# A change to a kernel

A Trainium2 kernel in Tile. Each change is traced through the code before it is run; then its result is given, and at the end why.

## The kernel

This version passes the check below. Parts that the changes do not touch are left out, as marked.

~~~python
import math
from contextlib import ExitStack
import concourse.bass as bass
import concourse.tile as tile
from concourse import bass_isa, mybir
from concourse._compat import with_exitstack
from concourse.masks import make_identity
FP = mybir.dt.float32
U32 = mybir.dt.uint32
I32 = mybir.dt.int32
AF = mybir.ActivationFunctionType
ALU = mybir.AluOpType
AX = mybir.AxisListType
P = 128
NEG = -1e30
LOWEST = -3e38
STAGES = ("landmark", "local", "causal", "experts")
def bc(ap, shape):
    return ap.to_broadcast(shape)
class Net:
    def __init__(self, tc, ctx, x, out):
        self.tc, self.nc, self.out = tc, tc.nc, out
        nc = self.nc
        self.NT = x.shape[0] * x.shape[1] // P
        self.B = x.shape[0]
        self.turn = 0
        self.const = ctx.enter_context(tc.tile_pool(name="const", bufs=1))
        self.small = ctx.enter_context(tc.tile_pool(name="small", bufs=4))
        self.big = ctx.enter_context(tc.tile_pool(name="big", bufs=2, space=bass.MemoryType.PSUM))
        self.one = ctx.enter_context(tc.tile_pool(name="one", bufs=4, space=bass.MemoryType.PSUM))
        self.x = self.const.tile([P, self.NT, P], FP, name="x")
        xt = x.flatten_outer_dims().rearrange("(t p) c -> p t c", p=P)
        for b in range(self.B):
            eng = nc.sync if b % 2 == 0 else nc.scalar
            eng.dma_start(out=self.x[:, 2 * b : 2 * b + 2, :], in_=xt[:, 2 * b : 2 * b + 2, :])
        self.ident = self.const.tile([P, P], FP, name="ident")
        make_identity(nc, self.ident)
        self.eps = self.const.tile([P, 1], FP, name="eps")
        nc.gpsimd.memset(self.eps, 1e-5)
    def psum2(self):
        return self.big.tile([P, 2, 512], FP, tag="big", name="ps2")
    def psum1(self):
        return self.one.tile([P, 512], FP, tag="one", name="ps1")
    def evac(self, out, in_):
        self.turn += 1
        if self.turn % 2:
            self.nc.scalar.copy(out, in_)
        else:
            self.nc.vector.tensor_copy(out, in_)
    def transpose(self, out, in_):
        n = in_.shape[0]
        self.nc.tensor.transpose(out, in_, self.ident[:n, :n])
    def load(self, pool, name, ap, shape, eng=None):
        t = pool.tile(shape, FP, name=name)
        (eng or self.nc.sync).dma_start(out=t, in_=ap)
        return t
    def load_rows(self, pool, name, ap, n):
        t = pool.tile([P, n], FP, name=name)
        self.nc.gpsimd.dma_start(out=t, in_=ap.partition_broadcast(P))
        return t
    def stats(self, mv, parts):
        nc = self.nc
        st = self.small.tile([P, len(parts), 6], FP, tag="bnst", name="bnst")
        for i, part in enumerate(parts):
            nc.vector.bn_stats(st[:, i, :], part)
        nc.vector.bn_aggr(mv, st.rearrange("p a b -> p (a b)"))
    def rstd(self, pool, mv, name):
        nc = self.nc
        r = pool.tile([P, self.NT], FP, name=name)
        nc.scalar.activation(r, mv[:, :, 1], AF.Sqrt, bias=self.eps)
        nc.vector.reciprocal(r, r)
        return r
    def ln(self, pool, name):
        mv = pool.tile([P, self.NT, 2], FP, name=f"mv_{name}")
        for t in range(self.NT):
            self.stats(mv[:, t, :], [self.x[:, t, :]])
        return mv, self.rstd(pool, mv, f"rs_{name}")
    def normal(self, out, in_, mv, rs, t):
        self.nc.vector.tensor_scalar(
            out, in_, mv[:, t, 0:1], rs[:, t : t + 1], ALU.subtract, ALU.mult
        )
    def ln_transposed(self, pool, work, name):
        mv, rs = self.ln(pool, name)
        hT = pool.tile([P, self.NT * P], FP, name=f"hT_{name}")
        for t0 in range(0, self.NT, 4):
            n = min(4, self.NT - t0)
            ps = self.psum1()
            for k in range(n):
                h = work.tile([P, P], FP, tag="lnh", name="lnh")
                self.normal(h, self.x[:, t0 + k, :], mv, rs, t0 + k)
                self.transpose(ps[:, k * P : (k + 1) * P], h)
            self.evac(hT[:, t0 * P : (t0 + n) * P], ps[:, : n * P])
        return hT
    def add_ln(self, pool, o, name, last=False):
        nc = self.nc
        mv = pool.tile([P, self.NT, 2], FP, name=f"omv_{name}")
        for t in range(self.NT):
            self.stats(mv[:, t, :], [o[:, t, :]])
        rs = self.rstd(pool, mv, f"ors_{name}")
        for t in range(self.NT):
            self.normal(o[:, t, :], o[:, t, :], mv, rs, t)
            nc.gpsimd.tensor_tensor(self.x[:, t, :], self.x[:, t, :], o[:, t, :], ALU.add)
            if last and t % 2:
                yt = self.out.flatten_outer_dims().rearrange("(t p) c -> p t c", p=P)
                eng = nc.sync if t % 4 == 1 else nc.scalar
                eng.dma_start(out=yt[:, t - 1 : t + 1, :], in_=self.x[:, t - 1 : t + 1, :])
    def heads_t(self, pool, tag, w, rhs, n, scale, bias, bufs):
        nc = self.nc
        ps = self.psum2() if n > P else self.psum1()
        flat = ps.rearrange("p a b -> p (a b)") if n > P else ps
        for g in range(4):
# ... lines 112 to 114 left out
        t = pool.tile([P, 4, n], FP, tag=tag, name=tag, bufs=bufs)
# ... lines 116 to 118 left out
        else:
            nc.vector.scalar_tensor_tensor(
                t, got, scale, bc(bias.unsqueeze(2), [P, 4, n]), ALU.mult, ALU.add
            )
        return t
    def values(self, pool, hT, w, b, bias, bufs):
        nc = self.nc
        ps = self.psum1()
        va = pool.tile([P, 2, 16, 9], FP, tag="va", name="va", bufs=bufs)
        nc.gpsimd.memset(va[:, :, :, 8:9], 1.0)
        for t in range(2):
            nc.tensor.matmul(
                ps[:, t * P : (t + 1) * P],
                lhsT=hT[:, (2 * b + t) * P : (2 * b + t + 1) * P],
                rhs=w,
                start=True,
                stop=True,
            )
            got = ps[:, t * P : (t + 1) * P].rearrange("p (h d) -> p h d", d=8)
            if bias is None:
                nc.scalar.copy(va[:, t, :, 0:8], got)
            else:
                nc.vector.tensor_tensor(
                    va[:, t, :, 0:8], got, bias.rearrange("p (h d) -> p h d", d=8), ALU.add
                )
        return va
    def landmark(self, wq, bq, wk, bk, wv, bv):
        nc, tc, NT, B = self.nc, self.tc, self.NT, self.B
        SC = 1.0 / math.sqrt(math.sqrt(8.0))
        with ExitStack() as ctx:
            keep = ctx.enter_context(tc.tile_pool(name="lm_keep", bufs=1))
            work = ctx.enter_context(tc.tile_pool(name="lm_work", bufs=2))
            wqs = self.load(keep, "wqs", wq, [P, 4, P])
            wks = self.load(keep, "wks", wk, [P, 4, P], nc.scalar)
            wvs = self.load(keep, "wvs", wv, [P, P])
            bqs = self.load(keep, "bqs", bq, [P, 4])
            bks = self.load(keep, "bks", bk, [P, 4])
            bvs = self.load_rows(keep, "bvs", bv, P)
            nc.vector.tensor_scalar(bqs, bqs, SC, None, ALU.mult)
            nc.vector.tensor_scalar(bks, bks, SC, None, ALU.mult)
            eyes = {}
            for v in (7.0, 15.0, 3.25):
                eyes[v] = keep.tile([P, P], FP, name=f"eye{int(v)}")
                nc.gpsimd.tensor_scalar(eyes[v], self.ident, v, None, ALU.mult)
            hT = self.ln_transposed(keep, work, "lm")
            hlT = keep.tile([P, NT * 64], FP, name="hlT")
            pairs = hT.rearrange("c (m s) -> c m s", s=2)
            for b in range(B):
                m = slice(b * P, (b + 1) * P)
                nc.gpsimd.tensor_tensor(hlT[:, m], pairs[:, m, 0], pairs[:, m, 1], ALU.add)
            o = keep.tile([P, NT, P], FP, name="lm_o")
            def landmarks(b):
                rhs = hlT[:, b * P : (b + 1) * P]
                ql = self.heads_t(work, "ql", wqs, rhs, P, 0.5 * SC, bqs, 2)
                kl = self.heads_t(work, "kl", wks, rhs, P, 0.5 * SC, bks, 2)
                return ql, kl
            def head(i):
                return 4 * (i % 4) + i // 4
            def score(ps, lhs, rhs, r, g0, n, m0=0):
                width = rhs.shape[2]
                for g in range(g0, g0 + n):
                    for jj in range(2):
                        p0 = 32 * (2 * r + jj)
                        nc.tensor.matmul(
                            ps[:, jj, (g - g0) * width : (g - g0 + 1) * width],
                            lhsT=lhs[p0 : p0 + 8, g, m0 : m0 + P],
                            rhs=rhs[p0 : p0 + 8, g, :],
                            start=True,
                            stop=True,
                        )
            def exponentials(tag, ps, n, width, sums=None):
                nm = self.small.tile([P, 2 * n], FP, tag=f"nm{n}", name="nm")
                flat = ps.rearrange("p j c -> p (j c)").rearrange("p (i c) -> p i c", c=width)
                nc.vector.tensor_reduce(nm, flat, AX.X, ALU.max, negate=True)
                e = work.tile([P, 2 * n, width], FP, tag=tag, name=tag)
                for i in range(2 * n):
                    nc.scalar.activation(
                        e[:, i, :],
                        flat[:, i, :],
                        AF.Exp,
                        bias=nm[:, i : i + 1],
                        accum_out=None if sums is None else sums[:, i : i + 1],
                    )
                return e
            def kernel_2(ql, kl, r):
                ps = self.psum2()
                score(ps, ql, kl, r, 0, 4)
                sums = self.small.tile([P, 8], FP, tag="sums", name="sums")
                e = exponentials("e2", ps, 4, P, sums)
                nc.vector.reciprocal(sums, sums)
                return e, sums
            cs = self.psum1()
            for b in range(B):
                ql, kl = landmarks(b)
                for r in range(2):
                    e, inv = kernel_2(ql, kl, r)
                    for i in range(8):
                        at = b * 16 + r * 8 + i
                        nc.tensor.matmul(
                            cs[:, at : at + 1],
                            lhsT=e[:, i, :],
                            rhs=inv[:, i : i + 1],
                            start=True,
                            stop=True,
                        )
            cm = keep.tile([P, 1], FP, name="cm")
            nc.vector.tensor_reduce(cm, cs[:, : B * 16], AX.X, ALU.max)
            inv_c = keep.tile([P, 1], FP, name="inv_c")
            nc.gpsimd.partition_all_reduce(inv_c, cm, P, bass_isa.ReduceOp.max)
            nc.vector.reciprocal(inv_c, inv_c)
            def front(b):
                rhs = hT[:, b * 256 : (b + 1) * 256]
                qp = self.heads_t(work, "qp", wqs, rhs, 256, SC, bqs, 2)
                kp = self.heads_t(work, "kp", wks, rhs, 256, SC, bks, 2)
                ql, kl = landmarks(b)
                va = self.values(work, hT, wvs, b, bvs, 2)
                k2, k2t = [], []
                for r in range(2):
                    e, inv = kernel_2(ql, kl, r)
                    k = work.tile([P, 8, P], FP, tag="k2", name="k2", bufs=4)
                    nc.gpsimd.tensor_tensor(
                        k, e, bc(inv.unsqueeze(2), [P, 8, P]), ALU.mult
                    )
                    pt = self.psum2()
                    ptf = pt.rearrange("p j c -> p (j c)")
                    for i in range(8):
                        self.transpose(ptf[:, i * P : (i + 1) * P], k[:, i, :])
                    kt = work.tile([P, 8, P], FP, tag="k2t", name="k2t")
                    nc.scalar.copy(kt.rearrange("p i m -> p (i m)"), ptf)
                    k2.append(k)
                    k2t.append(kt)
                yps = self.psum1()
                yv = yps[:, :144].rearrange("p (i d) -> p i d", d=9)
                for r in range(2):
                    for gh in range(2):
                        ps = self.psum2()
                        score(ps, ql, kp, r, 2 * gh, 2)
                        e = exponentials("e3", ps, 2, 256)
                        pt = self.psum2()
                        ptf = pt.rearrange("p j c -> p (j c)")
                        for i in range(4):
# ... lines 260 to 262 left out
                        et = work.tile([P, 8, P], FP, tag="e3t", name="e3t")
# ... lines 264 to 272 left out
                                    stop=(c == 1),
                                )
                yinv = self.small.tile([P, 16], FP, tag="yinv", name="yinv")
                nc.vector.reciprocal(yinv, yv[:, :, 8])
                y = work.tile([P, 16, 8], FP, tag="y", name="y", bufs=3)
                nc.vector.tensor_tensor(
                    y, yv[:, :, 0:8], bc(yinv.unsqueeze(2), [P, 16, 8]), ALU.mult
                )
                return qp, kl, k2, k2t, y
            def kernel_1(qp, kl):
                e1t = {}
                for t in range(2):
                    for r in range(2):
                        ps = self.psum2()
                        score(ps, qp, kl, r, 0, 4, t * P)
                        e = exponentials("e1", ps, 4, P)
                        pt = self.psum2()
                        ptf = pt.rearrange("p j c -> p (j c)")
                        for i in range(8):
                            self.transpose(ptf[:, i * P : (i + 1) * P], e[:, i, :])
                        et = work.tile([P, 8, P], FP, tag="e1t", name="e1t", bufs=4)
                        self.evac(et.rearrange("p i m -> p (i m)"), ptf)
                        e1t[t, r] = et
                return e1t
            def iterate(k2t, y):
                A = []
                for q in range(4):
                    ps = self.psum1()
                    for k in range(4):
                        kt = k2t[q // 2][:, 4 * (q % 2) + k, :]
                        nc.tensor.matmul(
                            ps[:, k * P : (k + 1) * P], lhsT=kt, rhs=kt, start=True, stop=True
                        )
                    a = work.tile([P, 4, P], FP, tag="A", name="A", bufs=6)
                    nc.scalar.activation(
                        a.rearrange("p k m -> p (k m)"), ps, AF.Copy, scale=inv_c
                    )
                    A.append(a)
                def product(lhs, rhs):
                    ps = self.psum1()
                    for k in range(4):
                        nc.tensor.matmul(
                            ps[:, k * P : (k + 1) * P],
                            lhsT=lhs[:, k, :],
                            rhs=rhs[:, k, :],
                            start=True,
                            stop=True,
                        )
                    return ps.rearrange("p (k m) -> p k m", k=4)
                def eye(v):
                    return bc(eyes[v].unsqueeze(1), [P, 4, P])
                for it in range(6):
                    t2, C = [], []
                    for q in range(4):
                        t1 = work.tile([P, 4, P], FP, tag="t1", name="t1", bufs=4)
                        nc.gpsimd.tensor_tensor(t1, eye(7.0), A[q], ALU.subtract)
                        got = product(A[q], t1)
                        t = work.tile([P, 4, P], FP, tag="t2", name="t2", bufs=4)
                        nc.vector.scalar_tensor_tensor(
                            t, got, -1.0, eye(15.0), ALU.mult, ALU.add
                        )
                        t2.append(t)
                    for q in range(4):
                        got = product(A[q], t2[q])
                        c = work.tile([P, 4, P], FP, tag="C", name="C", bufs=5)
                        nc.vector.scalar_tensor_tensor(
                            c, got, -0.25, eye(3.25), ALU.mult, ALU.add
                        )
                        C.append(c)
                    if it < 5:
                        for q in range(4):
                            got = product(A[q], C[q])
                            A[q] = work.tile([P, 4, P], FP, tag="A", name="A", bufs=6)
                            nc.scalar.copy(A[q], got)
                    ps = self.psum1()
                    for i in range(16):
                        nc.tensor.matmul(
                            ps[:, i * 8 : (i + 1) * 8],
                            lhsT=C[i // 4][:, i % 4, :],
                            rhs=y[:, i, :],
                            start=True,
                            stop=True,
                        )
                    y = work.tile([P, 16, 8], FP, tag="y", name="y", bufs=3)
                    nc.scalar.copy(y.rearrange("p i d -> p (i d)"), ps[:, :P])
                return y
            def finish(b, k2, y, e1t):
                ps = self.psum1()
                for i in range(16):
                    nc.tensor.matmul(
                        ps[:, i * 8 : (i + 1) * 8],
                        lhsT=k2[i // 8][:, i % 8, :],
                        rhs=y[:, i, :],
                        start=True,
                        stop=True,
                    )
                u = work.tile([P, 16, 9], FP, tag="u", name="u")
                nc.gpsimd.memset(u[:, :, 8:9], 1.0)
                nc.vector.tensor_scalar(
                    u[:, :, 0:8],
                    ps[:, :P].rearrange("p (i d) -> p i d", d=8),
                    inv_c,
                    None,
                    ALU.mult,
                )
                for t in range(2):
                    ps = self.psum1()
                    for i in range(16):
                        at = head(i) * 9
                        nc.tensor.matmul(
                            ps[:, at : at + 9],
                            lhsT=e1t[t, i // 8][:, i % 8, :],
                            rhs=u[:, i, :],
                            start=True,
                            stop=True,
                        )
                    self.heads_out(o[:, 2 * b + t, :], ps)
            qp, kl, k2, k2t, y = front(0)
            for b in range(B):
                y = iterate(k2t, y)
                e1t = kernel_1(qp, kl)
                ahead = front(b + 1) if b + 1 < B else None
                finish(b, k2, y, e1t)
                if ahead:
                    qp, kl, k2, k2t, y = ahead
            self.add_ln(keep, o, "lm")
    def heads_out(self, o, ps):
        nc = self.nc
        v = ps[:, :144].rearrange("p (h d) -> p h d", d=9)
        inv = self.small.tile([P, 16], FP, tag="oinv", name="oinv")
        nc.vector.reciprocal(inv, v[:, :, 8])
        nc.vector.tensor_tensor(
            o.rearrange("p (h d) -> p h d", d=8),
            v[:, :, 0:8],
            bc(inv.unsqueeze(2), [P, 16, 8]),
            ALU.mult,
        )
    def local(self, wqkv, qs, ks, wo, lg, lb, w1, b1, w2, b2, rot):
        nc, tc, NT, B = self.nc, self.tc, self.NT, self.B
        HID = w2.shape[1]
        CH = [(c, min(P, HID - c)) for c in range(0, HID, P)]
        with ExitStack() as ctx:
            keep = ctx.enter_context(tc.tile_pool(name="lo_keep", bufs=1))
            W = []
            rots = self.load(keep, "rots", rot.rearrange("a (t p) d -> p a t d", p=P), [P, 4, 2, 64])
            ones = keep.tile([1, P], FP, name="ones")
            nc.gpsimd.memset(ones, 1.0)
            for l in range(2):
                w = {}
                w["qkv"] = self.load(keep, f"wqkv{l}", wqkv[l], [P, 1536])
                w["wo"] = self.load(
                    keep, f"wo{l}", wo[l].rearrange("(k p) c -> p k c", p=P), [P, 4, P], nc.scalar
                )
                w["w1"] = self.load(keep, f"w1{l}", w1[l], [P, 2 * HID], nc.scalar)
                w["w2"] = keep.tile([P, len(CH), P], FP, name=f"w2{l}")
                w["b1"] = keep.tile([P, 2, len(CH)], FP, name=f"b1{l}")
                for k, (c, n) in enumerate(CH):
                    nc.sync.dma_start(out=w["w2"][:n, k, :], in_=w2[l, c : c + n, :])
                    for s in range(2):
                        nc.gpsimd.dma_start(
                            out=w["b1"][:n, s, k : k + 1],
                            in_=b1[l, s * HID + c : s * HID + c + n].unsqueeze(1),
                        )
                w["b2"] = self.load(keep, f"b2{l}", b2[l].unsqueeze(0), [1, P])
                w["lg"] = self.load(keep, f"lg{l}", lg[l].unsqueeze(1), [P, 1], nc.gpsimd)
                w["lb"] = self.load(keep, f"lb{l}", lb[l].unsqueeze(1), [P, 1], nc.gpsimd)
                for s, (name, sc, mul) in enumerate((("q", qs, 8.0), ("k", ks, 1.0))):
                    row = self.load_rows(keep, f"{name}s{l}", sc[l], 64)
                    t = keep.tile([P, 2, 2, 64], FP, name=f"rot{name}{l}")
# ... lines 442 to 454 left out
            for n, shift in ((128, 0), (192, 64)):
                m = keep.tile([P, n], FP, name=f"mask{n}")
# ... lines 457 to 466 left out
            z = keep.tile([P, NT, P], FP, name="z")
            mv, rs = self.ln(keep, "lo")
            for t in range(NT):
                self.normal(z[:, t, :], self.x[:, t, :], mv, rs, t)
            for l in range(2):
                self.local_attention(z, W[l], masks)
                self.local_ffn(z, W[l], CH, ones, HID)
            self.add_ln(keep, z, "lo")
    def local_attention(self, z, w, masks):
        nc, tc, B = self.nc, self.tc, self.B
        G = 2
        with ExitStack() as ctx:
            proj = ctx.enter_context(tc.tile_pool(name="la_proj", bufs=2 * G))
            work = ctx.enter_context(tc.tile_pool(name="la_work", bufs=2))
            def project(b, ss, bb):
                ps = self.psum1()
                for t in range(2):
                    self.transpose(ps[:, t * P : (t + 1) * P], z[:, 2 * b + t, :])
                sh = work.tile([P, 257], FP, tag="sh", name="sh")
# ... lines 486 to 488 left out
                qk = proj.tile([P, 2, 2, 8, 64], FP, tag="qk", name="qk")
                va = proj.tile([P, 2, 8, 65], FP, tag="lva", name="lva")
                vp = proj.tile([64, 8, 65], FP, tag="lvp", name="lvp")
                nc.gpsimd.memset(va[:, :, :, 64:65], 1.0)
                nc.gpsimd.memset(vp[:, :, 64:65], 1.0)
                for t in range(2):
                    cols = sh[:, t * P : (t + 1) * P]
                    for s, name in enumerate("qk"):
                        ps = self.psum1()
                        nc.tensor.matmul(
                            ps, lhsT=cols, rhs=w["qkv"][:, s * 512 : (s + 1) * 512],
# ... lines 500 to 503 left out
                        sq = work.tile([P, 8, 64], FP, tag="sq", name="sq")
                        nc.scalar.activation(sq, v, AF.Square)
                        nc.vector.tensor_reduce(ss[:, bb, t, s, :], sq, AX.X, ALU.add)
                        t1 = work.tile([P, 8, 64], FP, tag="rt1", name="rt1")
# ... lines 508 to 510 left out
                        t2 = work.tile([P, 8, 64], FP, tag="rt2", name="rt2")
# ... lines 512 to 518 left out
                        nc.gpsimd.tensor_tensor(qk[:, t, s, :, :], t1, t2, ALU.add)
                    ps = self.psum1()
                    nc.tensor.matmul(
                        ps, lhsT=cols, rhs=w["qkv"][:, 1024:1536], start=True, stop=True
                    )
                    nc.scalar.copy(va[:, t, :, 0:64], ps.rearrange("p (h d) -> p h d", d=64))
                ps = self.psum1()
                nc.tensor.matmul(
                    ps[0:64, :], lhsT=sh[:, 64:128], rhs=w["qkv"][:, 1024:1536],
                    start=True, stop=True,
                )
                nc.scalar.copy(vp[:, :, 0:64], ps[0:64, :].rearrange("p (h d) -> p h d", d=64))
                return qk, va, vp
            def prepare(b0):
                n = min(G, B - b0)
                ss = self.small.tile([P, n, 2, 2, 8], FP, tag="ss", name="ss")
                got = [project(b0 + bb, ss, bb) for bb in range(n)]
# ... lines 536 to 539 left out
                for bb, (qk, _, _) in enumerate(got):
                    for t in range(2):
# ... lines 542 to 545 left out
                        )
                return got
            def attend(b, qk, va, vp):
                kT = work.tile([P, 4, 256], FP, tag="kT", name="kT")
                qT = work.tile([P, 4, 256], FP, tag="qT", name="qT")
                for t in range(2):
                    for s, to in enumerate((qT, kT)):
                        ps = self.psum1()
                        v = qk[:, t, s].rearrange("p h d -> p (h d)")
                        for hp in range(4):
# ... lines 556 to 561 left out
                for t in range(2):
                    nk, k0 = (128, 0) if t == 0 else (192, 64)
                    per = 4 if t == 0 else 2
                    sm = work.tile([P, 8, nk], FP, tag=f"sm{t}", name="sm")
                    mx = self.small.tile([P, 8], FP, tag="lmx", name="lmx")
                    for hp0 in range(0, 4, per):
                        ps = self.psum2()
                        for hp in range(hp0, hp0 + per):
                            at = (hp - hp0) * nk
# ... lines 571 to 591 left out
                    nm = self.small.tile([P, 8], FP, tag="lnm", name="lnm")
# ... lines 593 to 598 left out
                    if t == 1:
                        ps = self.psum2()
                        flat = ps.rearrange("p j c -> p (j c)")
                        for h in range(8):
                            self.transpose(flat[0:64, h * P : (h + 1) * P], sm[:, h, 0:64])
                        pp = work.tile([64, 8, P], FP, tag="pp", name="pp")
                        self.evac(pp.rearrange("p h n -> p (h n)"), flat[0:64, :])
                        parts.append((pp, vp))
                    ps = self.psum2()
                    flat = ps.rearrange("p j c -> p (j c)")
                    for h in range(8):
                        self.transpose(flat[:, h * P : (h + 1) * P], sm[:, h, nk - P :])
                    pc = work.tile([P, 8, P], FP, tag="pc", name="pc")
                    self.evac(pc.rearrange("p h n -> p (h n)"), flat)
                    parts.append((pc, va[:, t]))
                    ps = self.psum2()
                    for h in range(8):
                        at = (h % 4) * 65
# ... lines 617 to 624 left out
                    inv = self.small.tile([P, 8], FP, tag="linv", name="linv")
                    ov = ps[:, :, :260].rearrange("p j (h d) -> p j h d", d=65)
                    nc.vector.reciprocal(inv.rearrange("p (j h) -> p j h", j=2), ov[:, :, :, 64])
                    ob = work.tile([P, 8, 64], FP, tag="ob", name="ob")
                    for j in range(2):
# ... lines 630 to 634 left out
                        )
                    ps = self.psum1()
                    flat = ob.rearrange("p h d -> p (h d)")
                    for k in range(4):
                        self.transpose(ps[:, k * P : (k + 1) * P], flat[:, k * P : (k + 1) * P])
                    oT = work.tile([P, 4, P], FP, tag="oT", name="oT")
                    self.evac(oT.rearrange("p k n -> p (k n)"), ps)
                    ps = self.psum1()
                    for k in range(4):
                        nc.tensor.matmul(
# ... lines 645 to 656 left out
    def local_ffn(self, z, w, CH, ones, HID):
        nc, tc, NT = self.nc, self.tc, self.NT
        with ExitStack() as ctx:
            keep = ctx.enter_context(tc.tile_pool(name="lf_keep", bufs=1))
            work = ctx.enter_context(tc.tile_pool(name="lf_work", bufs=2))
            zs = keep.tile([P, NT, 64], FP, name="zs")
            mv = keep.tile([P, NT, 2], FP, name="fmv")
# ... lines 664 to 670 left out
            for t0 in range(0, NT, 4):
                nt = min(4, NT - t0)
                n = nt * P
                ps = self.psum1()
                for k in range(nt):
                    h = work.tile([P, P], FP, tag="fh", name="fh")
                    self.normal(h[:, 0:64], z[:, t0 + k, 0:64], mv, rs, t0 + k)
                    self.normal(h[:, 64:P], zs[:, t0 + k, :], mv, rs, t0 + k)
                    self.transpose(ps[:, k * P : (k + 1) * P], h)
                hT = work.tile([P, 512], FP, tag="fhT", name="fhT")
                nc.vector.tensor_scalar(hT[:, :n], ps[:, :n], w["lg"], w["lb"], ALU.mult, ALU.add)
                u = work.tile([P, len(CH), 512], FP, tag="fu", name="fu")
                for k, (c, m) in enumerate(CH):
                    pg = self.psum1()
                    nc.tensor.matmul(
                        pg[:m, :n], lhsT=w["w1"][:, HID + c : HID + c + m], rhs=hT[:, :n],
                        start=True, stop=True,
                    )
                    pa = self.psum1()
                    nc.tensor.matmul(
                        pa[:m, :n], lhsT=w["w1"][:, c : c + m], rhs=hT[:, :n],
                        start=True, stop=True,
                    )
                    g = work.tile([P, 512], FP, tag="fg", name="fg")
                    nc.scalar.activation(
                        g[:m, :n], pg[:m, :n], AF.Gelu, bias=w["b1"][:m, 1, k : k + 1]
                    )
                    nc.vector.scalar_tensor_tensor(
                        u[:m, k, :n], pa[:m, :n], w["b1"][:m, 0, k : k + 1], g[:m, :n],
                        ALU.add, ALU.mult,
                    )
                ps = self.psum1()
                for i in range(nt):
                    to = ps[:, i * P : (i + 1) * P]
                    nc.tensor.matmul(to, lhsT=ones, rhs=w["b2"], start=True, stop=False)
                    for k, (c, m) in enumerate(CH):
                        nc.tensor.matmul(
                            to, lhsT=u[:m, k, i * P : (i + 1) * P], rhs=w["w2"][:m, k, :],
                            start=False, stop=(k == len(CH) - 1),
                        )
                zz = z[:, t0 : t0 + nt, :].rearrange("p t c -> p (t c)")
                nc.vector.tensor_tensor(zz, ps[:, :n], zz, ALU.add)
    def causal(self, wk, wq, wv, m):
        nc, tc, NT, B = self.nc, self.tc, self.NT, self.B
        SC = 1.0 / math.sqrt(128.0)
        with ExitStack() as ctx:
            keep = ctx.enter_context(tc.tile_pool(name="ca_keep", bufs=1))
            work = ctx.enter_context(tc.tile_pool(name="ca_work", bufs=2))
            wks = self.load(keep, "cwk", wk, [P, 4, P])
            wqs = self.load(keep, "cwq", wq, [P, 4, P], nc.scalar)
            wvs = self.load(keep, "cwv", wv, [P, P])
            ms = self.load_rows(keep, "ms", m, 16)
            rel_i = keep.tile([P, 256], I32, name="rel_i")
            nc.gpsimd.iota(rel_i, pattern=[[1, 256]], base=-128, channel_multiplier=-1)
            rel = keep.tile([P, 256], FP, name="rel")
            nc.vector.tensor_copy(rel, rel_i)
            mask = keep.tile([P, 256], FP, name="cmask")
            nc.gpsimd.memset(mask, 0.0)
            nc.gpsimd.affine_select(
                out=mask, in_=mask, compare_op=ALU.is_ge, fill=NEG,
                base=128, pattern=[[-1, 256]], channel_multiplier=1,
            )
            bm = keep.tile([P, 16, 256], FP, name="bm")
            for h in range(16):
                nc.vector.scalar_tensor_tensor(
                    bm[:, h, :], rel, ms[:, h : h + 1], mask, ALU.mult, ALU.add
                )
            hT = self.ln_transposed(keep, work, "ca")
            o = keep.tile([P, NT, P], FP, name="ca_o")
            for b in range(B):
                rhs = hT[:, b * 256 : (b + 1) * 256]
# ... lines 742 to 744 left out
                for t in range(2):
                    nk = P * (t + 1)
                    n = 4 // (t + 1)
                    xps = self.psum1()
                    for r in range(2):
                        for g0 in range(0, 4, n):
                            ps = self.psum2()
                            s = work.tile([P, 2 * n, nk], FP, tag="cs", name="cs")
                            mx = self.small.tile([P, 2 * n], FP, tag=f"cmx{t}", name="cmx")
# ... lines 754 to 774 left out
                            nm = self.small.tile([P, 2 * n], FP, tag=f"cnm{t}", name="cnm")
                            nc.vector.tensor_scalar(nm, mx, -1.0, None, ALU.mult)
                            for i in range(2 * n):
                                nc.scalar.activation(
                                    s[:, i, :], s[:, i, :], AF.Exp, bias=nm[:, i : i + 1]
                                )
                            pt = self.psum2()
                            flat = pt.rearrange("p j c -> p (j c)")
                            sf = s.rearrange("p i c -> p (i c)")
                            for i in range(8):
                                self.transpose(
                                    flat[:, i * P : (i + 1) * P], sf[:, i * P : (i + 1) * P]
                                )
                            et = work.tile([P, 8, P], FP, tag="cet", name="cet")
                            self.evac(et.rearrange("p i n -> p (i n)"), flat)
                            for i, (jj, g) in enumerate(heads):
                                h = 4 * g + 2 * r + jj
                                for c in range(t + 1):
                                    nc.tensor.matmul(
                                        xps[:, h * 9 : (h + 1) * 9],
                                        lhsT=et[:, i * (t + 1) + c, :],
                                        rhs=va[:, c, h, :],
                                        start=(c == 0),
                                        stop=(c == t),
                                    )
                    self.heads_out(o[:, 2 * b + t, :], xps)
            self.add_ln(keep, o, "ca")
    def experts(self, wg, bg, w1, w2):
        nc, tc, NT = self.nc, self.tc, self.NT
        with ExitStack() as ctx:
            keep = ctx.enter_context(tc.tile_pool(name="ex_keep", bufs=1))
            work = ctx.enter_context(tc.tile_pool(name="ex_work", bufs=2))
            wgs = self.load(keep, "wgs", wg, [P, 8])
            w1s = self.load(keep, "w1s", w1, [P, 512], nc.scalar)
            w2s = self.load(keep, "w2s", w2.rearrange("(k p) d -> p k d", p=P), [P, 4, P])
            bgs = self.load_rows(keep, "bgs", bg, 8)
            sel = keep.tile([8, 4, P], FP, name="sel")
            nc.gpsimd.memset(sel, 1.0)
            nc.gpsimd.affine_select(
                out=sel, in_=sel, compare_op=ALU.is_ge, fill=0.0,
                base=0, pattern=[[P, 4], [1, P]], channel_multiplier=-64,
            )
            nc.gpsimd.affine_select(
                out=sel, in_=sel, compare_op=ALU.is_ge, fill=0.0,
                base=63, pattern=[[-P, 4], [-1, P]], channel_multiplier=64,
            )
            num_i = keep.tile([P, 8], I32, name="num_i")
            nc.gpsimd.iota(num_i, pattern=[[1, 8]], base=0, channel_multiplier=0)
            num = keep.tile([P, 8], FP, name="num")
            nc.vector.tensor_copy(num, num_i)
            hT = self.ln_transposed(keep, work, "ex")
            ps = self.psum1()
            for t in range(NT):
                nc.tensor.matmul(
                    ps[:, t * 8 : (t + 1) * 8], lhsT=hT[:, t * P : (t + 1) * P], rhs=wgs,
                    start=True, stop=True,
                )
            lg = keep.tile([P, NT, 8], FP, name="lg")
# ... lines 833 to 838 left out
            top = keep.tile([P, NT, 8], FP, name="top")
            idx = keep.tile([P, NT, 8], U32, name="idx")
# ... lines 841 to 843 left out
            idf = keep.tile([P, NT, 2], FP, name="idf")
            nc.vector.tensor_copy(idf, idx[:, :, 0:2])
            g2 = keep.tile([P, NT], FP, name="g2")
            nc.vector.tensor_tensor(g2, top[:, :, 1], top[:, :, 0], ALU.subtract)
            nc.scalar.activation(g2, g2, AF.Exp)
            g1 = keep.tile([P, NT], FP, name="g1")
# ... lines 850 to 853 left out
            gate = keep.tile([P, NT, 8], FP, name="gate")
            for k, g in enumerate((g1, g2)):
                hot = keep.tile([P, NT, 8], FP, name=f"hot{k}")
# ... lines 857 to 866 left out
            o = keep.tile([P, NT, P], FP, name="ex_o")
            for t0 in range(0, NT, 4):
                nt = min(4, NT - t0)
                n = nt * P
                ps = self.psum1()
                for k in range(nt):
                    self.transpose(ps[0:8, k * P : (k + 1) * P], gate[:, t0 + k, :])
                gT = work.tile([8, 512], FP, tag="gT", name="gT")
                self.nc.vector.tensor_copy(gT[:, :n], ps[0:8, :n])
                u = work.tile([P, 4, 512], FP, tag="eu", name="eu")
                for k in range(4):
                    ph = self.psum1()
                    nc.tensor.matmul(
                        ph[:, :n], lhsT=w1s[:, k * P : (k + 1) * P],
                        rhs=hT[:, t0 * P : t0 * P + n], start=True, stop=True,
                    )
                    pg = self.psum1()
                    nc.tensor.matmul(
                        pg[:, :n], lhsT=sel[:, k, :], rhs=gT[:, :n], start=True, stop=True
                    )
                    g = work.tile([P, 512], FP, tag="eg", name="eg")
                    nc.scalar.activation(g[:, :n], ph[:, :n], AF.Gelu)
                    nc.vector.tensor_tensor(u[:, k, :n], pg[:, :n], g[:, :n], ALU.mult)
                ps = self.psum1()
                for i in range(nt):
                    for k in range(4):
# ... lines 893 to 898 left out
                        )
                self.evac(o[:, t0 : t0 + nt, :].rearrange("p t c -> p (t c)"), ps[:, :n])
            self.add_ln(keep, o, "ex", last=True)
@with_exitstack
def kernel_body(ctx: ExitStack, tc: tile.TileContext, a: dict, out: bass.AP):
    net = Net(tc, ctx, a["x"], out)
    if "landmark" in STAGES:
        net.landmark(a["wq"], a["bq"], a["wk"], a["bk"], a["wv"], a["bv"])
# ... lines 907 to 918 left out
def _padded(w):
    import numpy as np
    w = np.asarray(w)
    if w.ndim == 1:
        to = np.zeros((4, 32, 4), w.dtype)
        to[:, :8, :] = w.reshape(4, 4, 8).transpose(1, 2, 0)
        return to.reshape(128, 4)
    to = np.zeros((128, 4, 4, 32), w.dtype)
    to[..., :8] = w.reshape(128, 4, 4, 8)
    return to.reshape(128, 4, 128)
def _rotation():
    import numpy as np
# ... lines 931 to 939 left out
    sc = np.concatenate([scale, scale], 1)
    return np.stack([c * sc, s * sc, c / sc, s / sc]).astype(f)
def _arrays(i):
    import numpy as np
# ... lines 944 to 972 left out
    }
    return {k: np.ascontiguousarray(v) for k, v in out.items()}
def kernel(**inputs):
    import concourse.bacc as _bacc
# ... lines 977 to 981 left out
    for name, a in given.items():
        arrays[f"in_{name}_dram"] = a
        args[name] = nc.dram_tensor(
            f"in_{name}_dram", a.shape, mybir.dt.from_np(a.dtype), kind="ExternalInput"
        ).ap()
    out = nc.dram_tensor("out_0_dram", given["x"].shape, FP, kind="ExternalOutput").ap()
    with _tile.TileContext(nc) as tc:
        kernel_body(tc, args, out)
    r = _run(nc, [arrays], core_ids=[0])
    return r.results[0]["out_0_dram"]
~~~

## The check

Each version is built for the chip and then run in the instruction-level simulator with its race detector on. The run must end, and the outputs must be finite and agree with the reference within bounds. A version can fail by a data race, a semaphore race, a deadlock, NaN or inf, wrong values, a read of memory that it has not written, or a refusal by the build. The simulator fills memory that was never written with NaN and refuses most reads of bytes that still belong to an earlier tile. Tile gives a tile its slot at its first write; tiles of one tag take their slots in the order in which the code first writes them, while other ready work may be reordered; a deadlock over slots is found when the kernel is built.

## Change 1, to the kernel above

~~~diff
--- before.py
+++ after.py
@@ -26,8 +26,6 @@
         self.turn = 0
         self.const = ctx.enter_context(tc.tile_pool(name="const", bufs=1))
         self.small = ctx.enter_context(tc.tile_pool(name="small", bufs=4))
-        self.big = ctx.enter_context(tc.tile_pool(name="big", bufs=2, space=bass.MemoryType.PSUM))
-        self.one = ctx.enter_context(tc.tile_pool(name="one", bufs=4, space=bass.MemoryType.PSUM))
         self.x = self.const.tile([P, self.NT, P], FP, name="x")
         xt = x.flatten_outer_dims().rearrange("(t p) c -> p t c", p=P)
         for b in range(self.B):
@@ -37,6 +35,10 @@
         make_identity(nc, self.ident)
         self.eps = self.const.tile([P, 1], FP, name="eps")
         nc.gpsimd.memset(self.eps, 1e-5)
+    def psum(self, ctx, big, one, name):
+        tc, space = self.tc, bass.MemoryType.PSUM
+        self.big = ctx.enter_context(tc.tile_pool(name=f"big_{name}", bufs=big, space=space))
+        self.one = ctx.enter_context(tc.tile_pool(name=f"one_{name}", bufs=one, space=space))
     def psum2(self):
         return self.big.tile([P, 2, 512], FP, tag="big", name="ps2")
     def psum1(self):
@@ -146,6 +148,10 @@
         nc, tc, NT, B = self.nc, self.tc, self.NT, self.B
         SC = 1.0 / math.sqrt(math.sqrt(8.0))
         with ExitStack() as ctx:
+            self.psum(ctx, 2, 1, "lm")
+            chain = ctx.enter_context(
+                tc.tile_pool(name="lm_chain", bufs=3, space=bass.MemoryType.PSUM)
+            )
             keep = ctx.enter_context(tc.tile_pool(name="lm_keep", bufs=1))
             work = ctx.enter_context(tc.tile_pool(name="lm_work", bufs=2))
             wqs = self.load(keep, "wqs", wq, [P, 4, P])
@@ -294,10 +300,12 @@
                         self.evac(et.rearrange("p i m -> p (i m)"), ptf)
                         e1t[t, r] = et
                 return e1t
+            def psum_chain():
+                return chain.tile([P, 512], FP, tag="chain", name="psc")
             def iterate(k2t, y):
                 A = []
                 for q in range(4):
-                    ps = self.psum1()
+                    ps = psum_chain()
                     for k in range(4):
                         kt = k2t[q // 2][:, 4 * (q % 2) + k, :]
                         nc.tensor.matmul(
@@ -309,7 +317,7 @@
                     )
                     A.append(a)
                 def product(lhs, rhs):
-                    ps = self.psum1()
+                    ps = psum_chain()
                     for k in range(4):
                         nc.tensor.matmul(
                             ps[:, k * P : (k + 1) * P],
@@ -344,7 +352,7 @@
                             got = product(A[q], C[q])
                             A[q] = work.tile([P, 4, P], FP, tag="A", name="A", bufs=6)
                             nc.scalar.copy(A[q], got)
-                    ps = self.psum1()
+                    ps = psum_chain()
                     for i in range(16):
                         nc.tensor.matmul(
                             ps[:, i * 8 : (i + 1) * 8],
@@ -357,7 +365,7 @@
                     nc.scalar.copy(y.rearrange("p i d -> p (i d)"), ps[:, :P])
                 return y
             def finish(b, k2, y, e1t):
-                ps = self.psum1()
+                ps = psum_chain()
                 for i in range(16):
                     nc.tensor.matmul(
                         ps[:, i * 8 : (i + 1) * 8],
@@ -376,7 +384,7 @@
                     ALU.mult,
                 )
                 for t in range(2):
-                    ps = self.psum1()
+                    ps = psum_chain()
                     for i in range(16):
                         at = head(i) * 9
                         nc.tensor.matmul(
@@ -412,6 +420,7 @@
         HID = w2.shape[1]
         CH = [(c, min(P, HID - c)) for c in range(0, HID, P)]
         with ExitStack() as ctx:
+            self.psum(ctx, 2, 4, "lo")
             keep = ctx.enter_context(tc.tile_pool(name="lo_keep", bufs=1))
             W = []
             rots = self.load(keep, "rots", rot.rearrange("a (t p) d -> p a t d", p=P), [P, 4, 2, 64])
@@ -714,6 +723,7 @@
         nc, tc, NT, B = self.nc, self.tc, self.NT, self.B
         SC = 1.0 / math.sqrt(128.0)
         with ExitStack() as ctx:
+            self.psum(ctx, 2, 4, "ca")
             keep = ctx.enter_context(tc.tile_pool(name="ca_keep", bufs=1))
             work = ctx.enter_context(tc.tile_pool(name="ca_work", bufs=2))
             wks = self.load(keep, "cwk", wk, [P, 4, P])
@@ -802,6 +812,7 @@
     def experts(self, wg, bg, w1, w2):
         nc, tc, NT = self.nc, self.tc, self.NT
         with ExitStack() as ctx:
+            self.psum(ctx, 2, 4, "ex")
             keep = ctx.enter_context(tc.tile_pool(name="ex_keep", bufs=1))
             work = ctx.enter_context(tc.tile_pool(name="ex_work", bufs=2))
             wgs = self.load(keep, "wgs", wg, [P, 8])
~~~

### Trace

1. The hunks in order.
- `Net.__init__`: the PSUM pools `big` (2 slots) and `one` (4 slots) are removed.
- New method `psum(ctx, big, one, name)` opens both pools on a stage's own ExitStack and rebinds `self.big` and `self.one`.
- `landmark`: calls `self.psum(ctx, 2, 1, "lm")` and opens a further PSUM pool `lm_chain` with 3 slots.
- New `psum_chain()` returns a `[P, 512]` fp32 tile with tag `chain`.
- `iterate` (A matrices, `product`, the y product) and `finish` (first product, two output tiles) move from `psum1()` to `psum_chain()`.
- `local`, `causal`, `experts`: each calls `self.psum(ctx, 2, 4, ...)`.

2. PSUM space. A `big` tile is 2 x 512 x 4 = 4096 bytes, two banks; `one` and `chain` tiles are 2048 bytes, one bank each. In `landmark` the sum is 2*2 + 1 + 3 = 8 banks, or 16384 bytes per partition. The Trainium skill's page "PSUM — Partial Sum Buffer" gives 8 banks of 2 KiB per partition, so this fits exactly. The other stages take 2*2 + 4 = 8 banks. Each stage's pools sit on that stage's `with ExitStack() as ctx`, so one set is released before the next is opened. The space suspicion closes on that `with`.

3. New names. Is `self.big` or `self.one` used before it is bound? `__init__` fills `x`, `ident` and `eps` without calling `psum1` or `psum2`. In `landmark` the first user is `ln_transposed`, which comes after `self.psum(ctx, 2, 1, "lm")`. In `local`, `causal` and `experts` the call is the first line under the `with`. `local_attention` and `local_ffn` are called from inside the `local` block, so they see its pools. `psum_chain` is a closure defined before `iterate` and `finish` are called. Part of `tile_sandwich_kernel` is left out, so any use there cannot be read.

4. The `chain` tag with 3 slots. In `iterate`, q = 0..3 each writes one tile and reads it by `nc.scalar.activation(... ps, AF.Copy, scale=inv_c)`. Slot 0 is needed again at q = 3, when the q = 0 tile has a finished reader that depends only on `inv_c`. In the `it` loop every `got` is consumed by the next DVE or ACT line before another `product` call. The last trip (it = 5) skips the `if it < 5` products and still copies `ps[:, :P]` into `y`. `finish` writes a tile, reads it into `u`, then writes one tile per t, each read by `heads_out`. No `chain` tile is held open while a later one must be produced to free it. Nothing circular is found here.

5. Matmul operands and banks in the moved code are the same shapes: 4 x 128 = 512 columns, one bank. The readers are ACT and DVE, which may read PSUM. `tensor_tensor` on GpSimd in `iterate` reads `t1`, `A` and `eyes`, all in SBUF. Operand legality closes there.

6. The `one` tag with a single slot, in code order. `ln_transposed`: each group of four tiles calls `ps = self.psum1()`, fills it with transposes, then `self.evac(hT...)` reads it. The next group waits for that evacuation, which depends on nothing later. That part runs serially but finishes.

7. Next comes `cs = self.psum1()`, outside `for b in range(B)`. The slot is taken at the first write, not at this call. Trip b = 0 runs `ql, kl = landmarks(b)`. `landmarks` passes n = `P` to `heads_t`, whose printed line is `ps = self.psum2() if n > P else self.psum1()`. Since 128 > 128 is false, both calls take a `one` tile. The remaining lines of `heads_t` are partly left out, but the printed `else` branch reads `got` with a scalar_tensor_tensor into `t`, and that branch applies because `bqs` and `bks` are passed as bias. The ql tile takes the slot, is read and freed; the kl tile does the same. `kernel_2(ql, kl, 0)` uses `psum2` only. Then `nc.tensor.matmul(cs[:, at : at + 1], ...)` at `at` = 0 is the first write of `cs`, which takes the only slot.

8. When is `cs` released? Its accessors are the matmuls for all b, r, i and the reader `nc.vector.tensor_reduce(cm, cs[:, : B * 16], AX.X, ALU.max)` after the loop. The release depends on all of them, so the slot stays taken until the reduction has read `cs`.

9. Trip b = 1: `landmarks(1)` calls `heads_t` for ql and again asks for a `one` tile. The slot belongs to `cs`. The ql projection waits for the release of `cs`; that release waits for the reduction; the reduction waits for the matmuls at `at` = 16..31; those need `e` from `kernel_2`, which needs the ql that is waiting. This is a cycle.

10. Can the scheduler avoid it by running `landmarks(1)` before the first `cs` matmul? Tiles of one tag are first written in code order: ql(0), kl(0), cs, ql(1). The first write of `cs` precedes ql(1) in the code, so the order is fixed and the cycle holds on every schedule. With four slots as before, `cs` held one and three were left.

11. Does the case need B of at least 2? `B` is `x.shape[0]`, and its value is not printed. With B = 1 there is no second trip. The code is written for several batches: x is loaded with alternating queues by `b % 2`, `front(b + 1) if b + 1 < B` runs one batch ahead, and `G = 2` batches are grouped in `local_attention`. B = 1 would leave all of these idle, so it is unlikely.

12. The other long-lived `one` tile is `yps` in `front`. It is taken after `landmarks(b)` and `values` have finished with theirs. In its r, gh loops the printed calls are `self.psum2()` only; some lines there are left out. It is freed after the reads into `yinv` and `y`. For the `one` slot, `front(b + 1)` then waits only for those reads. No cycle shows there.

13. Weighing: space, names, operands and the `chain` rotation close. The remaining fault is the `cs` tile occupying the single `one` slot across trips that need the same slot. For B of 2 or more it is certain on any schedule, and it should be met at the build, before any value is computed. The forecast is a deadlock over slots.

Verdict before the run: it deadlocks (chance of passing: 3 in 100).

### Result

The version deadlocked.

~~~text
DeadlockException: Deadlock detected!
Tile va_3678 (needed by I-3679, InstMemset from kernel.py::130) is waiting for a slot of tag 'va' (without tag= or offset=, a tile's tag is its name) of pool 'lm_work' (bufs=2); all of that tag's slots are held by va_1570, va_2594.
Tile u_4984 (needed by I-4985, InstMemset from kernel.py::378) is waiting for a slot of tag 'u' (without tag= or offset=, a tile's tag is its name) of pool 'lm_work' (bufs=2); all of that tag's slots are held by u_2816, u_3900.
Tile ps1_426 (needed by I-427, InstMatmult from kernel.py::114) is waiting for a slot of tag 'one' of pool 'one_lm' (bufs=1); all of that tag's slots are held by ps1_351.
If the tiles on a line above must be live at the same time, raise bufs= for their tag or give some of them another tag.
  line 999, in kernel: with _tile.TileContext(nc) as tc:
~~~

## Trying a fix

Steps 7 to 10 found this fault: ps1_351, holding the one slot of tag 'one' in 'one_lm', is likely `cs`, and ps1_426 a projection tile in `landmarks(1)`. The 'va' and 'u' lines likely follow from that stall. `cs` belongs in the three-slot `chain` pool.

~~~diff
--- before.py
+++ after.py
@@ -214,5 +214,5 @@
                 nc.vector.reciprocal(sums, sums)
                 return e, sums
-            cs = self.psum1()
+            cs = chain.tile([P, 512], FP, tag="chain", name="cs")
             for b in range(B):
                 ql, kl = landmarks(b)
~~~

`cs` now holds one of three `chain` slots until the reduction into `cm`; the loop that fills it uses no other `chain` tile. The projections get `one` to themselves, and the PSUM total stays at 8 banks. In `iterate` two slots are free even before `cs` is released, and that release needs nothing from `iterate`. `yps` still holds the single `one` slot in `front`, where the left-out lines are a small risk. A pass is likely. Chance of passing: 90 in 100.

The patched version passed the check.

The pass confirms that `cs` in the single `one` slot was the fault, and that 8 banks and `yps` in that slot are accepted; the patched version was not run on a chip. The patch cures the fault for the check. It gives up one of three `chain` slots until the reduction into `cm` has read `cs`. By the printed code, two slots each for `one` and `chain` would also fit; no run tested that.

## Why change 1 failed

The rule is the check's: a slot is given at the first write, in code order within a tag. A tile that is written in every trip and read only after the loop keeps its slot meanwhile, so another tile of its tag that a later trip first writes, and on which the remaining writes of the held tile depend, needs a second slot. Before the change, `bufs=4` left three slots beside `cs`.

On a chip. The build stops while the instructions are being ordered, so no program exists and nothing reaches a chip.

The trace in hindsight. The forecast was right by the right cause; steps 7 to 9 decided it, and step 10 closed the reordering doubt.

Step 4, "a finished reader that depends only on `inv_c`", is false: that activation also reads `ps`, so it depends on four matmuls too. Step 5, "the same shapes: 4 x 128 = 512 columns", is false for some of the moved tiles: the y product and `finish`'s first tile fill 128 columns, its output tiles 144. Step 5 also has GpSimd read `t1`; it writes it and reads `eyes` and `A`.

Step 11's doubt is settled: three `u` tiles in the message require B of at least 3. Step 7 leaned on partly left-out `heads_t` lines; the message's matmul agrees. Step 12 partly rested on left-out lines of `front`; the patched version, which leaves `yps` in the single `one` slot, passed.

To carry over. When a change cuts a tag's slots, find each tile of that tag that is written inside a loop but read only after it, and check whether a later trip first-writes another tile of the same tag. With one slot that is a cycle when the held tile's remaining writes depend on that other tile, as the later matmuls into `cs` depend on the projections.
